# A change to a kernel

A Trainium2 kernel in raw Bass. Each change is traced through the code before it is run; then its result is given, and at the end why.

## The reference

~~~python
import numpy as np
import jax
import jax.numpy as jnp
def _softmax(x, axis=-1):
    return jax.nn.softmax(x, axis=axis)
def _gelu(x):
    return jax.nn.gelu(x, approximate=True)
def _silu(x):
    return jax.nn.silu(x)
def _sigmoid(x):
    return jax.nn.sigmoid(x)
def _layernorm(x, axis=-1, eps=1e-05):
    m = jnp.mean(x, axis=axis, keepdims=True)
    v = jnp.var(x, axis=axis, keepdims=True)
    return (x - m) / jnp.sqrt(v + eps)
def _scatter_add(tgt, idx, src, axis=0):
    return tgt.at[idx].add(src)
def _segment_sum(src, seg, n):
    return jax.ops.segment_sum(src, seg, n)
kernel_name = 'mk_recurrent_d1_jaxref_r8_49a0fe'
def setup_inputs(seed: int=0):
    np.random.seed(seed)
    _w = jnp.asarray
    def _L0_attn_setup():
        import jax, jax.numpy as jnp
        import numpy as np
        EMBED = 128
        HEADS = 16
        SPARSITY = 4
        B, S = (2, 256)
        def _mask(seq_len):
            i = jnp.arange(seq_len)[:, None]
            j = jnp.arange(seq_len)[None, :]
            upper = j > i
            return upper | upper & ((j - i) % SPARSITY != 0)
        key = jax.random.key(seed)
        k0, k1, k2, k3, k4 = jax.random.split(key, 5)
        E = EMBED
        x = jax.random.normal(k0, (B, S, E), jnp.float32)
        in_proj_w = jax.random.normal(k1, (3 * E, E), jnp.float32) * E ** (-0.5)
        in_proj_b = jax.random.normal(k2, (3 * E,), jnp.float32) * 0.02
        out_proj_w = jax.random.normal(k3, (E, E), jnp.float32) * E ** (-0.5)
        out_proj_b = jax.random.normal(k4, (E,), jnp.float32) * 0.02
        return {'x': x, 'in_proj_w': in_proj_w, 'in_proj_b': in_proj_b, 'out_proj_w': out_proj_w, 'out_proj_b': out_proj_b}
    _L0_attn_in = _L0_attn_setup()
    def _L0_ffn_setup():
        import jax, jax.numpy as jnp
        import numpy as np
        from jax import lax
        B, L, D, E, K, DFF = (4, 256, 128, 8, 2, 256)
        key = jax.random.key(seed)
        k1, k2, k3, k4, k5 = jax.random.split(key, 5)
        s = 0.02
        return {'x': jax.random.normal(k1, (B, L, D), dtype=jnp.float32), 'Wr': jax.random.normal(k2, (D, E), dtype=jnp.float32) * s, 'Wg': jax.random.normal(k3, (E, D, DFF), dtype=jnp.float32) * s, 'Wu': jax.random.normal(k4, (E, D, DFF), dtype=jnp.float32) * s, 'Wd': jax.random.normal(k5, (E, DFF, D), dtype=jnp.float32) * s}
    _L0_ffn_in = _L0_ffn_setup()
    _d = {'L0_attn_x': _L0_attn_in['x'], 'L0_attn_in_proj_w': _L0_attn_in['in_proj_w'], 'L0_attn_in_proj_b': _L0_attn_in['in_proj_b'], 'L0_attn_out_proj_w': _L0_attn_in['out_proj_w'], 'L0_attn_out_proj_b': _L0_attn_in['out_proj_b'], 'L0_ffn_Wr': _L0_ffn_in['Wr'], 'L0_ffn_Wg': _L0_ffn_in['Wg'], 'L0_ffn_Wu': _L0_ffn_in['Wu'], 'L0_ffn_Wd': _L0_ffn_in['Wd']}
    _x0 = _d['L0_attn_x']
    _d['L0_attn_x'] = jax.random.normal(jax.random.fold_in(jax.random.key(seed), 1), (2, 1024, 128), dtype=_x0.dtype)
    del _x0
    return _d
def reference(L0_attn_x, L0_attn_in_proj_w, L0_attn_in_proj_b, L0_attn_out_proj_w, L0_attn_out_proj_b, L0_ffn_Wr, L0_ffn_Wg, L0_ffn_Wu, L0_ffn_Wd):
    def _L0_attn_ref(x, in_proj_w, in_proj_b, out_proj_w, out_proj_b):
        import jax, jax.numpy as jnp
        import numpy as np
        EMBED = 128
        HEADS = 16
        SPARSITY = 4
        B, S = (2, 256)
        def _mask(seq_len):
            i = jnp.arange(seq_len)[:, None]
            j = jnp.arange(seq_len)[None, :]
            upper = j > i
            return upper | upper & ((j - i) % SPARSITY != 0)
        b, s, e = x.shape
        h = HEADS
        d = e // h
        qkv = x @ in_proj_w.T + in_proj_b
        q, k, v = jnp.split(qkv, 3, axis=-1)
        q = q.reshape(b, s, h, d)
        k = k.reshape(b, s, h, d)
        v = v.reshape(b, s, h, d)
        scores = jnp.einsum('bqhd,bkhd->bhqk', q, k) * d ** (-0.5)
        scores = jnp.where(_mask(s)[None, None], -jnp.inf, scores)
        attn = jax.nn.softmax(scores, axis=-1)
        ctx = jnp.einsum('bhqk,bkhd->bqhd', attn, v).reshape(b, s, e)
        return ctx @ out_proj_w.T + out_proj_b
    def _L0_ffn_ref(x, Wr, Wg, Wu, Wd):
        import jax, jax.numpy as jnp
        import numpy as np
        from jax import lax
        B, L, D, E, K, DFF = (4, 256, 128, 8, 2, 256)
        Bq, Lq, Dq = x.shape
        T = Bq * Lq
        xf = x.reshape(T, Dq)
        probs = jax.nn.softmax(xf @ Wr, axis=-1)
        k_vals, k_ids = lax.top_k(probs, K)
        k_w = k_vals / jnp.sum(k_vals, axis=-1, keepdims=True)
        combine = jnp.zeros((T, probs.shape[-1]), dtype=x.dtype)
        combine = combine.at[jnp.arange(T)[:, None], k_ids].add(k_w)
        def step(acc, params):
            wg, wu, wd, ce = params
            h = jax.nn.relu(xf @ wg) * (xf @ wu)
            return (acc + ce[:, None] * (h @ wd), None)
        acc0 = jnp.zeros((T, Dq), dtype=x.dtype)
        out, _ = lax.scan(step, acc0, (Wg, Wu, Wd, combine.T))
        return out.reshape(Bq, Lq, Dq)
    x = L0_attn_x
    xn = _layernorm(x, axis=-1)
    s = _L0_attn_ref(xn, L0_attn_in_proj_w, L0_attn_in_proj_b, L0_attn_out_proj_w, L0_attn_out_proj_b)
    g = _silu(_L0_ffn_ref(xn, L0_ffn_Wr, L0_ffn_Wg, L0_ffn_Wu, L0_ffn_Wd))
    x = x + s * g
    return x
_drawn_inputs = setup_inputs
def setup_inputs(seed=0):
    import zlib
    import numpy as np
    out = dict(_drawn_inputs(seed))
    spreads = {}
    factors = {'L0_attn_in_proj_w': 8.0,
     'L0_attn_in_proj_b': 8.0,
     'L0_attn_out_proj_w': 8.0,
     'L0_attn_out_proj_b': 182.482,
     'L0_ffn_Wr': 8.0,
     'L0_ffn_Wg': 8.0,
     'L0_ffn_Wu': 8.0,
     'L0_ffn_Wd': 8.0}
    for name, (base, spread) in spreads.items():
        noise = np.random.default_rng([zlib.crc32(name.encode()), seed]).standard_normal(out[name].shape)
        drawn = base * np.exp(spread * noise) if base else spread * noise
        out[name] = jnp.asarray(drawn.astype(out[name].dtype))
    for name, factor in factors.items():
        out[name] = (out[name] * factor).astype(out[name].dtype)
    return out
~~~

## The kernel

This version passes the check below. Parts that the changes do not touch are left out, as marked.

~~~python
from contextlib import ExitStack
import concourse.bass as bass
from concourse import mybir
F32 = mybir.dt.float32
F32R = mybir.dt.float32r
BF16 = mybir.dt.bfloat16
ALU = mybir.AluOpType
ACT = mybir.ActivationFunctionType
X = mybir.AxisListType.X
P = 128
B, S, E = 2, 1024, 128
H, D = 16, 8
G = 4
GROUPS = H // G
PAIRS = G // 2
UNITS = B * GROUPS
TILES = B * S // P
QB = S // P
CH = 512
CHUNKS = S // CH
EXPERTS, DFF = 8, 256
FC = DFF // P
TOK = B * S // UNITS
Q_PARTS = (0, 0, 0, 1, 1, 2)
K_PARTS = (0, 1, 2, 0, 1, 0)
NT = len(Q_PARTS)
ROWS = NT * D
HALF = P // 2
SLOT = P // G
VW = D + 1
SCALE = float(D) ** -0.5
EPS = 1e-5
MASKED = -1e30
def heads_of_tiles(w):
    return [(0, G)] if w * G <= 2 * CH else [(0, G // 2), (G // 2, G // 2)]
def span_a(qb, kc):
    return min(CH, (qb + 1) * P - kc * CH), kc == qb * P // CH
def span_b(qc, kb):
    q0 = max(qc * CH, kb * P)
    return q0, (qc + 1) * CH - q0, kb * P >= qc * CH
A_TILES = [(qb, kc, h0, nh) for qb in range(QB) for kc in range(qb * P // CH + 1)
           for h0, nh in heads_of_tiles(span_a(qb, kc)[0])]
B_STEPS = [(qc, kb) for qc in range(CHUNKS) for kb in range((qc + 1) * CH // P)]
B_TILES = [(s, h0, nh) for s, at in enumerate(B_STEPS) for h0, nh in heads_of_tiles(span_b(*at)[1])]
NA, NB, NBT = len(A_TILES), len(B_STEPS), len(B_TILES)
LAST_STEP = [max(i for i, (q, _) in enumerate(B_STEPS) if q == qc) for qc in range(CHUNKS)]
HOSTED = 11
TURN_STEP = LAST_STEP[0] + 4
NC = EXPERTS * FC
LAG = 3
RING = 4
MAX_SLOT = NA - HOSTED
SILU_AT = (1, 2, 4, 5)
INPUTS_AT = (3, 4, 5, 9, 15)
XP = 4
M_STEPS, SILU_STEPS, CTX_STEPS = 5, 4, 2
M_COLS = 2 * 3 * PAIRS * QB
V_TILES = [(0, 3), (3, 6), (6, 8)]
V_STEPS = 2 * len(V_TILES)
FIRST_ROUND = 13
PIECES = [(0, 4), (4, 8), (8, 16)]
def phase_1_order(first):
    tiles = list(range(0 if first else HOSTED, NA))
    order = []
    if first:
        order += [("max", i) for i in tiles[:FIRST_ROUND]]
        tiles = tiles[FIRST_ROUND:]
# ... lines 68 to 74 left out
def build(nc, x, w_in, b_in, b_in_row, w_out, b_out, w_router, w_gate, w_up, w_down, out):
    q_scr = nc.dram_tensor("q_scratch", (B, P, NT, S), BF16).ap()
    k_scr = nc.dram_tensor("k_scratch", (B, P, NT, S), BF16).ap()
    ce_scr = nc.dram_tensor("combine_scratch", (EXPERTS, B * S), F32).ap()
    ctx = ExitStack()
    with ctx:
        def sb(name, shape, dt=F32):
            return ctx.enter_context(nc.sbuf_tensor(name, shape, dt))
        def sem(name):
            return ctx.enter_context(nc.semaphore(name))
        ps = ctx.enter_context(nc.psum_tensor("ps", [P, 8, CH], F32))
# ... lines 86 to 91 left out
        b_o = sb("b_o", [P, 1])
        w_hi = [sb(f"w_hi{i}", [P, EXPERTS * DFF], F32R) for i in range(3)]
        w_lo = [sb(f"w_lo{i}", [P, EXPERTS * DFF], F32R) for i in range(3)]
        ident = sb("ident", [P, P])
        ident_h = sb("ident_h", [P, P], BF16)
        mask_q = sb("mask_q", [P, P], BF16)
        mask_k = sb("mask_k", [P, P], BF16)
        rank = sb("rank", [P, EXPERTS])
        ones_rows = sb("ones_rows", [3, 2 * S], BF16)
        q_a = sb("q_a", [P, PAIRS, S], BF16)
        k_a = sb("k_a", [P, PAIRS, 2, S], BF16)
        q_b = sb("q_b", [P, PAIRS, S], BF16)
        k_b = sb("k_b", [P, PAIRS, 2, S], BF16)
        v_all = sb("v_all", [P, UNITS, QB, G, VW])
        v_b = sb("v_b", [P, QB, G, VW])
# ... lines 107 to 109 left out
        xw_lo = sb("xw_lo", [P, EXPERTS, TOK], F32R)
        xc_hi = sb("xc_hi", [P, TOK], F32R)
        xc_lo = sb("xc_lo", [P, TOK], F32R)
        early = sb("early", [P, 3 * S])
        hid_hi = sb("hid_hi", [P, RING, TOK], F32R)
        hid_lo = sb("hid_lo", [P, RING, TOK], F32R)
        probs = sb("probs", [P, 2, G, CH])
        mx = sb("mx", [P, CHUNKS, 2, PAIRS, QB])
        top_m = sb("top_m", [P, 2, PAIRS, QB])
        m_rest = sb("m_rest", [P, 2, PAIRS, QB])
        m_parts = sb("m_parts", [P, 2, 3, PAIRS, QB], BF16)
        m_t = sb("m_t", [M_COLS, P], BF16)
        rsum = sb("rsum", [P, 4, G])
        ctx_n = sb("ctx_n", [P, UNITS, QB, G * D])
        ctx_row = sb("ctx_row", [P, TILES, E])
        g_t = sb("g_t", [P, B * S])
        stat = sb("stat", [P, 8, TILES])
        warm = sb("warm", [P, 2])
        rt = sb("rt", [P, 8, TILES, EXPERTS])
        rs = sb("rs", [P, 8, TILES])
        ce_t = sb("ce_t", [P, P])
        parts_0 = early[:, :].bitcast(BF16).rearrange("p (i r s) -> p i r s", i=2, r=3)
        hid = early[:, 0:RING * TOK].rearrange("p (r t) -> p r t", t=TOK)
        gate = early[:, 4 * TOK:6 * TOK].rearrange("p (r t) -> p r t", t=TOK)
        silu_b = early[:, 6 * TOK:9 * TOK].rearrange("p (r t) -> p r t", t=TOK)
        raw_t = early[:, 9 * TOK:9 * TOK + CH]
        x_cur = early[:, 9 * TOK + CH:10 * TOK + CH]
        w_raw = [ctx_n[:, :, :, :].rearrange("p u t e -> p (u t e)"), g_t[:, :],
                 ctx_row[:, :, :].rearrange("p t e -> p (t e)")]
        pool_of = probs[:, :, :, :].rearrange("p a g c -> p (a g c)")
        centre = [pool_of[:, 0:S], pool_of[:, 3 * S:4 * S]]
        parts_1 = pool_of[:, 0:3 * S].bitcast(BF16).rearrange("p (i r s) -> p i r s", i=2, r=3)
        parts = [parts_0, parts_1]
        square = ce_b[:, :, :].rearrange("p e t -> p (e t)")
        rest = xw[:, :, :].rearrange("p (r e) t -> p r (e t)", r=4)
        xw_f = xw[:, :, :].rearrange("p e t -> p (e t)")
        ctx_t, y_t = xw_f[:, 0:CH], xw_f[:, CH:2 * CH]
# ... lines 147 to 155 left out
        masks_ready = sem("masks_ready")
# ... lines 157 to 160 left out
        pool_step = sem("pool_step")
# ... lines 162 to 198 left out
        a_reduced = sem("a_reduced")
# ... lines 200 to 206 left out
        hid_lo_ready = sem("hid_lo_ready")
        ffn_done = sem("ffn_done")
        ez_done = sem("ez_done")
        silu_step = sem("silu_step")
        b_scored = sem("b_scored")
        exp_done = sem("exp_done")
        pv_done = sem("pv_done")
        raw_copied = sem("raw_copied")
        raw_turned = sem("raw_turned")
        ctx_step = sem("ctx_step")
        ctx_gathered = sem("ctx_gathered")
        ctx_turned = sem("ctx_turned")
        ctxt_ready = sem("ctxt_ready")
# ... lines 220 to 224 left out
        block = ctx.enter_context(nc.Block())
        def gu_bank(s):
            return (2 if s in (12, 13) else 4) + s % 2
        def tile_view(bank, nh, w):
            if nh == G:
                return ps[:, bank:bank + 2, :].rearrange("p a c -> p (a c)")[:, 0:G * w]\
                    .rearrange("p (h w) -> p h w", w=w)
            return ps[:, bank:bank + 2, 0:w]
        def part(k, r):
            c, i = k // 2, k % 2
            return parts[c // CHUNKS][:, i, r, (c % CHUNKS) * CH:(c % CHUNKS + 1) * CH]
        def centre_of(i):
            t0, t1 = PIECES[i]
            b = t0 // QB
            return centre[b][:, (t0 - b * QB) * E:(t1 - b * QB) * E]
        def vr_place(t0, t1):
            w = E + EXPERTS
            k = (0, 1, 6)[t0 // 3]
            return ps[:, k, 0:(t1 - t0) * w].rearrange("p (t w) -> p t w", w=w)
        def qk_bank(k):
            return 2 + 2 * (k % 2) + k // 2 % 2
        @block.sync
        def _(sp):
            xv = x.rearrange("b (t p) e -> p (b t) e", p=P)
            def load_x(i):
                t0, t1 = PIECES[i]
                sp.dma_start(x_sb[:, t0:t1, :], xv[:, t0:t1, :]).then_inc(x_loaded[i], 16)
# ... lines 252 to 262 left out
            def store_part(b, i, rows, run, done):
                first, count = (0, 3, 5)[run], (3, 2, 1)[run]
                src = (parts[b][rows, 0, run:run + 1, :].to_broadcast([rows.stop - rows.start, count, S])
                       if i == 0 else parts[b][rows, 1, 0:count, :])
                sp.dma_start((q_scr, k_scr)[i][b, rows, first:first + count, :], src).then_inc(done, 16)
            q_u = q_scr.rearrange("b (g a c d) t s -> (b g) c (d t) a s", g=GROUPS, a=PAIRS, c=2)
            k_u = k_scr.rearrange("b (g a c d) t s -> (b g) c (d t) a s", g=GROUPS, a=PAIRS, c=2)
            def load_qk(q_to, k_to, n, done):
                for hh in range(2):
                    r = slice(hh * HALF, hh * HALF + ROWS)
                    sp.dma_start(q_to[r, :, :], q_u[n, hh]).then_inc(done, 16)
                    sp.dma_start(k_to[r, :, hh, :], k_u[n, hh]).then_inc(done, 16)
            def load_ce(n):
                src = ce_scr[:, bass.ts(n, TOK)].unsqueeze(0).to_broadcast([P, EXPERTS, TOK])
                sp.dma_start(ce_b[:, :, :], src).then_inc(ce_loaded, 16)
            def load_x_cur(n):
                sp.dma_start(x_cur, xn_t[:, bass.ts(n, TOK)]).then_inc(x_cur_loaded, 16)
            def load_b(n):
                load_qk(q_b, k_b, n, b_loaded)
                sp.dma_start(v_b[:, :, :, :].rearrange("p k g s -> p (k g s)"),
                             v_flat[:, bass.ts(n, QB * G * VW)]).then_inc(b_loaded, 16)
            def load_m(n):
                sp.wait_ge(m_copied, n + 1)
                for hh in range(2):
                    r = hh * HALF + ROWS
                    sp.dma_start(q_b[r:r + 3, :, :].rearrange("r a (b q) -> r a b q", q=P),
                                 m_t[hh * M_COLS // 2:(hh + 1) * M_COLS // 2, :]).then_inc(m_loaded, 16)
# ... lines 290 to 323 left out
            sp.wait_ge(scr_others, 16 * NT)
            sp.wait_ge(a_scored, NA)
            load_qk(q_a, k_a, 1, a_loaded)
            load_m(0)
            def unit_loads(n, following):
                sp.wait_ge(weighted, n * XP)
                load_ce(n)
                load_x_cur(n)
                sp.wait_ge(pv_done, n * NB)
                load_b(n)
                if following:
                    sp.wait_ge(a_scored, n * NA + NA)
                    load_qk(q_a, k_a, n + 1, a_loaded)
                load_m(n)
# ... lines 338 to 343 left out
                sp.dma_start(ov[:, 4 * c:4 * c + 4, :], o_sb[c % 2].rearrange("p (t e) -> p t e", e=E))\
                  .then_inc(stored[c % 2], 16)
            for i in range(2):
                sp.wait_ge(stored[i], 16 * B * CHUNKS // 2)
        @block.gpsimd
        def _(pool):
            for m in (ident, ident_h, mask_q):
                nc.gpsimd.memset(m[:, :], 0.0)
            nc.gpsimd.memset(mask_k[:, :], 0.0).then_inc(pool_step, 1)
            pool.wait_ge(pool_step, 1)
            for m in (ident, ident_h):
                nc.gpsimd.affine_select(out=m[:, :], in_=m[:, :], compare_op=ALU.not_equal, fill=1.0, base=0,
                                        pattern=[[-1, P]], channel_multiplier=1)
            nc.gpsimd.affine_select(out=mask_q[:, :], in_=mask_q[:, :], compare_op=ALU.is_ge, fill=MASKED, base=0,
                                    pattern=[[-1, P]], channel_multiplier=1)
            nc.gpsimd.affine_select(out=mask_k[:, :], in_=mask_k[:, :], compare_op=ALU.is_ge, fill=MASKED,
                                    base=0, pattern=[[1, P]], channel_multiplier=-1).then_inc(masks_ready, 1)
            nc.gpsimd.memset(ones_rows[:, :], 1.0).then_inc(ones_ready, 1)
            nc.gpsimd.memset(q_a[:, :, :].bitcast(F32), 0.0).then_inc(zero_ready, 1)
            nc.gpsimd.memset(k_a[:, :, :, :].bitcast(F32), 0.0).then_inc(zero_ready, 1)
            t = slice(PIECES[-1][0] * E, PIECES[-1][1] * E)
            xc = centre_of(len(PIECES) - 1).rearrange("p (t e) -> p t e", e=E)
            pool.wait_ge(x_loaded[-1], 16)
            pool.wait_ge(mean_ready, 1)
            nc.gpsimd.tensor_tensor(xc, x_sb[:, PIECES[-1][0]:, :],
                                    stat[:, 0, PIECES[-1][0]:].unsqueeze(2).to_broadcast([P, xc.shape[1], E]),
                                    ALU.subtract).then_inc(centred_last, 1)
            pool.wait_ge(centred_last, 1)
            nc.gpsimd.tensor_tensor(square[:, t], centre_of(len(PIECES) - 1), centre_of(len(PIECES) - 1), ALU.mult).then_inc(squared_last, 1)
            def low_parts(b):
                for k in range(4 * b, 4 * b + 4):
                    pool.wait_ge(mid_ready, k + 1)
                    nc.gpsimd.tensor_tensor(part(k, 2), rest[:, k % 4, :], part(k, 1), ALU.subtract)\
                      .then_inc(low_ready, 1)
            def weights_low(i):
                pool.wait_ge(w_hi_ready, i + 1)
                nc.gpsimd.tensor_tensor(w_lo[i][:, :], w_raw[i], w_hi[i][:, :].bitcast(F32), ALU.subtract)\
                  .then_inc(w_lo_ready, 1)
# ... lines 382 to 384 left out
            weights_low(2)
            nc.gpsimd.memset(q_b[:, :, :].bitcast(F32), 0.0).then_inc(zero_ready, 1)
            nc.gpsimd.memset(k_b[:, :, :, :].bitcast(F32), 0.0).then_inc(zero_ready, 1)
            low_parts(1)
            def piece(i):
                return slice(i * EXPERTS // XP, (i + 1) * EXPERTS // XP)
            def weigh_inputs(i, x_of):
                nc.gpsimd.tensor_tensor(xw[:, piece(i), :], ce_b[:, piece(i), :],
                                        x_of.unsqueeze(1).to_broadcast([P, EXPERTS // XP, TOK]), ALU.mult)\
                  .then_inc(weighted, 1)
            def low_tokens(n, x_of):
                pool.wait_ge(x_hi_ready, n * (XP + 1) + 1)
                nc.gpsimd.tensor_tensor(xc_lo[:, :], x_of, xc_hi[:, :].bitcast(F32), ALU.subtract)\
                  .then_inc(x_lo_ready, 1)
            def low_inputs(n, i):
                pool.wait_ge(x_hi_ready, n * (XP + 1) + i + 2)
                nc.gpsimd.tensor_tensor(xw_lo[:, piece(i), :], xw[:, piece(i), :],
                                        xw_hi[:, piece(i), :].bitcast(F32), ALU.subtract)\
                  .then_inc(x_lo_ready, 1)
            def hidden_low(n, s):
                pool.wait_ge(hid_hi_ready, n * NC + s + 1)
                nc.gpsimd.tensor_tensor(hid_lo[:, s % RING, :], hid[:, s % RING, :],
                                        hid_hi[:, s % RING, :].bitcast(F32), ALU.subtract)\
                  .then_inc(hid_lo_ready, 1)
            x_first = xn_t[:, 0:TOK]
            pool.wait_ge(low_ready, 4 * B)
            pool.wait_ge(ce_loaded, 16)
            weigh_inputs(0, x_first)
            low_tokens(0, x_first)
# ... lines 414 to 416 left out
            for s in range(NC):
                if s in (2, 6):
                    weigh_inputs(s // 4 + 2, x_first)
                if s in (4, 8):
                    low_inputs(0, s // 4 + 1)
                hidden_low(0, s)
            with pool.Fori(1, UNITS) as n:
                pool.wait_ge(gu_done, n * NC)
                pool.wait_ge(ce_loaded, n * 16 + 16)
                pool.wait_ge(x_cur_loaded, n * 16)
                weigh_inputs(0, x_cur)
                low_tokens(n, x_cur)
                for i in range(XP):
                    if i + 1 < XP:
                        weigh_inputs(i + 1, x_cur)
                    low_inputs(n, i)
                for s in range(NC):
                    hidden_low(n, s)
        @block.scalar
        def _(act):
            def squares(i):
                t = slice(PIECES[i][0] * E, PIECES[i][1] * E)
                act.wait_ge(centred, i + 1)
                nc.scalar.activation(square[:, t], centre_of(i), ACT.Square).then_inc(squared, 1)
            def deviation(i):
                t = slice(*PIECES[i])
                act.wait_ge(var_ready, i + 1)
                nc.scalar.activation(stat[:, 2, t], stat[:, 1, t], ACT.Sqrt).then_inc(sd_ready, 1)
            def turned_x(c):
                act.wait_ge(xn_turned, (1, 2, 4, 3)[c])
                nc.scalar.activation(xn_t[:, c * CH:(c + 1) * CH], ps[:, 6 + c % 2, :], ACT.Copy).then_inc(xnt_ready, 1)
            def high(k):
                if k == 0:
                    act.wait_ge(proj_loaded, 48)
                act.wait_ge(qk_done, k + 1)
                nc.scalar.activation(part(k, 0), ps[:, qk_bank(k), :], ACT.Identity, bias=b_qk[:, k % 2:k % 2 + 1])\
                  .then_inc(high_ready, 1)
            def mid(k):
                act.wait_ge(rest_ready, k + 1)
                nc.scalar.activation(part(k, 1), rest[:, k % 4, :], ACT.Copy).then_inc(mid_ready, 1)
            def weights_high(i):
                act.wait_ge(w_loaded[i], 16)
                nc.scalar.activation(w_hi[i][:, :], w_raw[i], ACT.Copy).then_inc(w_hi_ready, 1)
# ... lines 460 to 490 left out
            def hidden_high(n, s):
                act.wait_ge(hid_ready, n * NC + s + 1)
                nc.scalar.activation(hid_hi[:, s % RING, :], hid[:, s % RING, :], ACT.Copy)\
                  .then_inc(hid_hi_ready, 1)
            def inputs_high(n, i, first=False):
                if i == 0:
                    if not first:
                        act.wait_ge(x_cur_loaded, n * 16)
                    nc.scalar.activation(xc_hi[:, :], xn_t[:, 0:TOK] if first else x_cur, ACT.Copy).then_inc(x_hi_ready, 1)
                else:
                    e = slice((i - 1) * EXPERTS // XP, i * EXPERTS // XP)
                    act.wait_ge(weighted, n * XP + i)
                    nc.scalar.activation(xw_hi[:, e, :], xw[:, e, :], ACT.Copy).then_inc(x_hi_ready, 1)
            def phase_1(n, first):
                order = phase_1_order(first)
                turn_at = order.index(("maxima", 0))
                for at, (what, s) in enumerate(order):
                    if what == "ffn":
                        if first and s == 0:
                            for k in range(3):
                                inputs_high(n, k, True)
                        act.wait_ge(gu_done, n * NC + s + 1)
                        nc.scalar.activation(gate[:, s % 2, :], ps[:, gu_bank(s), 0:TOK], ACT.Relu)\
                          .then_inc(relu_done, 1)
                        if s >= 1:
                            hidden_high(n, s - 1)
                        if first and s in (3, 7):
                            inputs_high(n, s // 4 + 3, True)
                    if at == turn_at + 3:
                        act.wait_ge(m_turned, n + 1)
                        nc.scalar.activation(m_t[:, :], ps[0:M_COLS, 6, 0:P // 2].bitcast(BF16), ACT.Copy)\
                          .then_inc(m_copied, 1)
                hidden_high(n, NC - 1)
            def phase_2(n, following):
                for i, (s, h0, nh) in enumerate(B_TILES):
                    w = span_b(*B_STEPS[s])[1]
                    act.wait_ge(b_scored, n * NBT + i + 1)
                    nc.scalar.activation(probs[:, s % 2, h0:h0 + nh, 0:w],
                                         tile_view(2 * (i % 2), nh, w), ACT.Exp, scale=SCALE).then_inc(exp_done, 1)
                    if following is not None and i in INPUTS_AT:
                        inputs_high(following, INPUTS_AT.index(i))
                    if i == 3:
                        act.wait_ge(ffn_done, n + 1)
                        nc.scalar.activation(silu_b[:, 0, :], ps[:, 7, 0:TOK], ACT.Exp, scale=-1.0)\
                          .then_inc(ez_done, 1)
# ... lines 536 to 545 left out
            def link(ins):
                steps[0] += 1
                ins.then_inc(dve_step, 1)
                dve.wait_ge(dve_step, steps[0])
# ... lines 550 to 562 left out
            def variance(i):
                t = slice(*PIECES[i])
                if i < len(PIECES) - 1:
                    dve.wait_ge(squared, i + 1)
                else:
                    dve.wait_ge(squared_last, 1)
                link(nc.vector.tensor_reduce(stat[:, 1, t], square_t[:, t, :], X, ALU.add))
                nc.vector.tensor_scalar(stat[:, 1, t], stat[:, 1, t], 1.0 / E, EPS, ALU.mult, ALU.add)\
                  .then_inc(var_ready, 1)
# ... lines 572 to 582 left out
            def rest_of(k):
                if k == 0:
                    dve.wait_ge(proj_loaded, 48)
                dve.wait_ge(high_ready, k + 1)
                if k >= 4:
                    dve.wait_ge(low_ready, k - 3)
                nc.vector.scalar_tensor_tensor(out=rest[:, k % 4, :], in0=ps[:, qk_bank(k), :],
                                               scalar=b_qk[:, k % 2:k % 2 + 1], in1=part(k, 0),
                                               op0=ALU.add, op1=ALU.subtract).then_inc(rest_ready, 1)
# ... lines 592 to 602 left out
            def wide(a):
                return a.unsqueeze(2).to_broadcast([P, TILES, EXPERTS])
# ... lines 605 to 613 left out
                def first_of(v, top, eq, key, at, mask):
                    link(nc.vector.tensor_tensor(rt[:, eq, :, :], v, wide(rs[:, top, :]), ALU.is_equal))
                    link(nc.vector.tensor_tensor(rt[:, key, :, :], rt[:, eq, :, :], rank_w, ALU.mult))
                    link(nc.vector.tensor_reduce(rs[:, at, :], rt[:, key, :, :], X, ALU.max))
                    link(nc.vector.tensor_tensor(rt[:, mask, :, :], rt[:, key, :, :], wide(rs[:, at, :]),
                                                 ALU.is_equal))
# ... lines 620 to 653 left out
            def raw_copy(n, qc):
                dve.wait_ge(pv_done, n * NB + LAST_STEP[qc] + 1)
                nc.vector.tensor_copy(raw_t, ps[:, 6, :]).then_inc(raw_copied, 1)
            def ctx_norm(n, qc):
                at = n * CHUNKS + qc
                dve.wait_ge(raw_turned, at + 1)
                raw = ps[:, 7, :].rearrange("p (t g s) -> p t g s", t=4, s=SLOT)
                nc.vector.reciprocal(rsum[:, :, :], raw[:, :, :, D]).then_inc(ctx_step, 1)
                dve.wait_ge(ctx_step, at * CTX_STEPS + 1)
                nc.vector.tensor_tensor(
                    ctx_f[:, bass.ts(n, QB * G * D)].rearrange("p (t g d) -> p t g d", g=G, d=D)[:, 4 * qc:4 * qc + 4],
                    raw[:, :, :, 0:D], rsum[:, :, :].unsqueeze(3).to_broadcast([P, 4, G, D]), ALU.mult)\
                  .then_inc(ctx_step, 1)
            def reduce_tile(n, i, bank):
                qb, kc, h0, nh = A_TILES[i]
                w, _ = span_a(qb, kc)
                dve.wait_ge(a_scored, n * NA + i + 1)
                src = tile_view(bank, nh, w).rearrange("p (a c) w -> p a c w", c=2)
                dst = mx[:, kc, :, h0 // 2:(h0 + nh) // 2, qb].rearrange("p c a -> p a c")
                nc.vector.tensor_reduce(dst, src, X, ALU.max).then_inc(a_reduced, 1)
            def hidden(n, s):
                dve.wait_ge(relu_done, n * NC + s + 1)
                nc.vector.tensor_tensor(hid[:, s % RING, :], gate[:, s % 2, :], ps[:, gu_bank(s), TOK:2 * TOK],
                                        ALU.mult).then_inc(hid_ready, 1)
# ... lines 678 to 706 left out
            def gather(c):
                b, t0 = c // CHUNKS, (c % CHUNKS) * 4
                dve.wait_ge(ctx_step, ((b * GROUPS + GROUPS - 1) * CHUNKS + c % CHUNKS + 1) * CTX_STEPS)
                nc.vector.tensor_copy(
                    ctx_row[:, 4 * c:4 * c + 4, :].rearrange("p t (g e) -> p t g e", g=GROUPS),
                    ctx_n[:, b * GROUPS:(b + 1) * GROUPS, t0:t0 + 4, :].rearrange("p g t e -> p t g e"))\
                  .then_inc(ctx_gathered, 1)
            def turned_ctx(c):
                dve.wait_ge(ctx_turned, c + 1)
                nc.vector.tensor_copy(ctx_t, ps[:, 4 + 3 * c % 2, :]).then_inc(ctxt_ready, 1)
            def gated(c):
                dve.wait_ge(proj_done, c + 1)
                if c == 0:
                    dve.wait_ge(out_loaded, 32)
                dve.wait_ge(silu_step, ((c + 1) * CH // TOK) * SILU_STEPS)
                nc.vector.scalar_tensor_tensor(out=y_t, in0=ps[:, 4 + (3 * c + 1) % 2, :], scalar=b_o[:, 0:1],
                                               in1=g_t[:, c * CH:(c + 1) * CH], op0=ALU.add, op1=ALU.mult)\
                  .then_inc(y_ready, 1)
            def residual(c):
                dve.wait_ge(y_turned, c + 1)
                if c >= 2:
                    dve.wait_ge(stored[c % 2], 16 * (c // 2))
                nc.vector.tensor_tensor(o_sb[c % 2], ps[:, 4 + 3 * c % 2, :],
                                        x_sb[:, 4 * c:4 * c + 4, :].rearrange("p t e -> p (t e)"), ALU.add)\
                  .then_inc(o_ready, 1)
            def phase_1(n, first):
                for at, (what, i) in enumerate(phase_1_order(first)):
                    if what == "max":
                        reduce_tile(n, i, 2 * (i % 2))
                    elif what == "ffn":
                        hidden(n, i)
                    else:
                        split_max(n)
                    if not first and at == 1:
                        ctx_norm(n - 1, CHUNKS - 1)
            def phase_2(n, following):
                for s in range(HOSTED):
                    reduce_tile(following, s, 4)
                    if s == LAST_STEP[0]:
                        raw_copy(n, 0)
                    if s == TURN_STEP:
                        ctx_norm(n, 0)
                    if s in SILU_AT:
                        silu(n, SILU_AT.index(s))
                raw_copy(n, CHUNKS - 1)
# ... lines 752 to 778 left out
        def _(pe):
            def turn_x(c):
                pe.wait_ge(xn_ready, min(c, len(PIECES) - 1) + 1)
                if c >= 2:
                    pe.wait_ge(xnt_ready, 2)
                for t in range(4):
                    mm = nc.tensor.transpose(ps[:, 6 + c % 2, t * P:(t + 1) * P],
                                             centre[c // CHUNKS][:, c % CHUNKS * CH + t * E:c % CHUNKS * CH + (t + 1) * E],
                                             ident[:, :])
                mm.then_inc(xn_turned, 1)
            def project_qk(c):
                pe.wait_ge(xnt_ready, c + 1)
                for k in (2 * c, 2 * c + 1):
                    if k >= 4:
                        pe.wait_ge(rest_ready, k - 3)
                    nc.tensor.matmul(ps[:, qk_bank(k), :], w_in_sb[:, (k % 2) * E:(k % 2 + 1) * E],
                                     xn_t[:, c * CH:(c + 1) * CH], start=True, stop=True).then_inc(qk_done, 1)
            def project_v(b):
                for j, (t0, t1) in enumerate(V_TILES):
                    if b:
                        pe.wait_ge(v_ready, 2 * j + 2)
                    for t in range(t0, t1):
                        mm = nc.tensor.matmul(vr_place(t0, t1)[:, t - t0, :],
                                              xn_t[:, b * S + t * P:b * S + (t + 1) * P], w_in_sb[:, 2 * E:],
                                              start=True, stop=True)
                    mm.then_inc(v_done, 1)
# ... lines 805 to 821 left out
            def three(out_ap, hi, lo, x_hi, x_lo, start=True, stop=True):
                nc.tensor.matmul(out_ap, hi, x_hi, start=start, stop=False)
                nc.tensor.matmul(out_ap, hi, x_lo, start=False, stop=False)
                return nc.tensor.matmul(out_ap, lo, x_hi, start=False, stop=stop)
            def gate_up(n, s):
                e, c = s // FC, s % FC
                if c == 0 and e % (EXPERTS // XP) == 0:
                    pe.wait_ge(x_lo_ready, n * (XP + 1) + e * XP // EXPERTS + 2)
                f = slice(e * DFF + c * P, e * DFF + (c + 1) * P)
                k = gu_bank(s)
                before = [t for t in range(s) if gu_bank(t) == k]
                if before:
                    pe.wait_ge(hid_ready, n * NC + before[-1] + 1)
                three(ps[:, k, 0:TOK], w_hi[0][:, f], w_lo[0][:, f], xc_hi[:, :], xc_lo[:, :])
                three(ps[:, k, TOK:2 * TOK], w_hi[1][:, f], w_lo[1][:, f], xw_hi[:, e, :], xw_lo[:, e, :])\
                    .then_inc(gu_done, 1)
            def down(n, s):
                pe.wait_ge(hid_lo_ready, n * NC + s + 1)
                f = slice(s * E, (s + 1) * E)
                mm = three(ps[:, 7, 0:TOK], w_hi[2][:, f], w_lo[2][:, f], hid_hi[:, s % RING, :],
                           hid_lo[:, s % RING, :], start=(s == 0), stop=(s == NC - 1))
                if s == NC - 1:
                    mm.then_inc(ffn_done, 1)
            def score(bank, h0, nh, w, stationary, moving, mask_at, mask):
                view = tile_view(bank, nh, w)
                for h in range(nh):
                    mm = nc.tensor.matmul(view[:, h, :], stationary(h0 + h), moving(h0 + h),
                                          start=True, stop=mask_at is None)
                    if mask_at is not None:
                        mm = nc.tensor.matmul(view[:, h, mask_at:mask_at + P], ident_h[:, :], mask[:, :],
                                              start=False, stop=True)
                return mm
            def score_a(n, i, bank):
                qb, kc, h0, nh = A_TILES[i]
                w, diagonal = span_a(qb, kc)
                score(bank, h0, nh, w, lambda h: q_a[:, h // 2, qb * P:(qb + 1) * P],
                      lambda h: k_a[:, h // 2, h % 2, kc * CH:kc * CH + w],
                      w - P if diagonal else None, mask_q).then_inc(a_scored, 1)
            def score_b(n, i):
                s, h0, nh = B_TILES[i]
                q0, w, diagonal = span_b(*B_STEPS[s])
                kb = B_STEPS[s][1]
                if i >= 2:
                    pe.wait_ge(exp_done, n * NBT + i - 1)
                score(2 * (i % 2), h0, nh, w, lambda h: k_b[:, h // 2, h % 2, kb * P:(kb + 1) * P],
                      lambda h: q_b[:, h // 2, q0:q0 + w], 0 if diagonal else None, mask_k).then_inc(b_scored, 1)
            def weigh(n, s):
                qc, kb = B_STEPS[s]
                w = span_b(qc, kb)[1]
                tiles = max(i for i, t in enumerate(B_TILES) if t[0] == s) + 1
                pe.wait_ge(exp_done, n * NBT + tiles)
                if kb == 0 and qc:
                    pe.wait_ge(raw_copied, n * CHUNKS + qc)
                for g in range(G):
                    mm = nc.tensor.matmul(ps[SLOT * g:SLOT * g + VW, 6, CH - w:CH], v_b[:, kb, g, :],
                                          probs[:, s % 2, g, 0:w], start=(kb == 0), stop=(s == LAST_STEP[qc]))
                mm.then_inc(pv_done, 1)
            def turn_raw(n, qc):
                pe.wait_ge(raw_copied, n * CHUNKS + qc + 1)
                for t in range(4):
                    mm = nc.tensor.transpose(ps[:, 7, t * P:(t + 1) * P], raw_t[:, t * P:(t + 1) * P], ident[:, :])
                mm.then_inc(raw_turned, 1)
            def turn_max(n):
                pe.wait_ge(m_step, n * M_STEPS + M_STEPS)
                nc.tensor.transpose(ps[0:M_COLS, 6, 0:P // 2].bitcast(BF16),
                                    m_parts[:, :, :, :, :].rearrange("p c r a q -> p (c r a q)"),
                                    ident_h[:, :]).then_inc(m_turned, 1)
            def phase_1(n, first):
                order = phase_1_order(first)
                turn_at = order.index(("maxima", 0)) + 2
                for at, (what, i) in enumerate(order):
                    if what == "max":
                        if i >= (0 if first else HOSTED) + 2:
                            pe.wait_ge(a_reduced, n * NA + i - 1)
                        score_a(n, i, 2 * (i % 2))
                    elif what == "ffn":
                        if i == 12:
                            pe.wait_ge(a_reduced, n * NA + NA)
                        if first and i == 0:
                            pe.wait_ge(w_lo_ready, 2)
                        if first or i:
                            gate_up(n, i)
                        if first and i == LAG:
                            pe.wait_ge(w_lo_ready, 3)
                        if not first and i == 1:
                            turn_raw(n - 1, CHUNKS - 1)
                        if not first and i == LAG:
                            pe.wait_ge(ctx_step, n * CHUNKS * CTX_STEPS)
                        if i >= LAG:
                            down(n, i - LAG)
                    if at == turn_at:
                        turn_max(n)
            def phase_2(n, beside, closing=None):
                pe.wait_ge(b_loaded, n * 80 + 80)
                pe.wait_ge(m_loaded, n * 32 + 32)
                tile = 0
                for s in range(NB):
                    while tile < NBT and B_TILES[tile][0] == s:
                        score_b(n, tile)
                        if s == 0:
                            down(n, NC - LAG + tile)
                        tile += 1
                    if s == 0:
                        down(n, NC - 1)
                    if s >= 1:
                        weigh(n, s - 1)
                    if s == TURN_STEP:
                        pe.wait_ge(silu_step, n * SILU_STEPS + SILU_STEPS)
                        turn_raw(n, 0)
                    beside(s)
                if closing:
                    closing()
                weigh(n, NB - 1)
            def hosted(following):
                def beside(s):
                    if s == 0:
                        pe.wait_ge(a_loaded, following * 64 + 64)
                    if s < HOSTED:
                        if s >= 1:
                            pe.wait_ge(a_reduced, following * NA + s)
                        score_a(following, s, 4)
                return beside
            def first_step(following):
                def closing():
                    pe.wait_ge(a_reduced, following * NA + HOSTED)
                    gate_up(following, 0)
                return closing
            def turn_ctx(c):
                pe.wait_ge(ctx_gathered, c + 1)
                for t in range(4):
                    mm = nc.tensor.transpose(ps[:, 4 + 3 * c % 2, t * P:(t + 1) * P], ctx_row[:, 4 * c + t, :],
                                             ident[:, :])
                mm.then_inc(ctx_turned, 1)
            def project(c):
                pe.wait_ge(ctxt_ready, c + 1)
                if c == 0:
                    pe.wait_ge(out_loaded, 32)
                else:
                    pe.wait_ge(o_ready, c)
                nc.tensor.matmul(ps[:, 4 + (3 * c + 1) % 2, :], w_out_sb[:, :], ctx_t, start=True, stop=True)\
                  .then_inc(proj_done, 1)
            def turn_y(c):
                pe.wait_ge(y_ready, c + 1)
                for t in range(4):
                    mm = nc.tensor.transpose(ps[:, 4 + 3 * c % 2, t * P:(t + 1) * P], y_t[:, t * P:(t + 1) * P],
                                             ident[:, :])
                mm.then_inc(y_turned, 1)
            pe.wait_ge(rest_ready, 4 * B)
            pe.wait_ge(a_loaded, 64)
            phase_1(0, True)
            pe.wait_ge(ones_placed, 32)
            with pe.Fori(1, UNITS) as n:
                phase_2(n - 1, hosted(n), first_step(n))
                phase_1(n, False)
            output = {1: (turn_ctx, 0), 2: (project, 0), 3: (turn_y, 0), 4: (turn_ctx, 1), 5: (project, 1),
                      7: (turn_y, 1), 9: (turn_ctx, 2), 10: (project, 2), 11: (turn_y, 2)}
            def output_beside(s):
                if s in output:
                    step, c = output[s]
                    step(c)
# ... lines 982 to 986 left out
def kernel(L0_attn_x, L0_attn_in_proj_w, L0_attn_in_proj_b, L0_attn_out_proj_w, L0_attn_out_proj_b,
# ... lines 988 to 1006 left out
    args = [nc.dram_tensor(n, a.shape, mb.dt.from_np(a.dtype), kind="ExternalInput").ap() for n, a in arrays.items()]
    out = nc.dram_tensor("out", (B, S, E), mb.dt.float32, kind="ExternalOutput").ap()
# ... lines 1009 to 1012 left out
~~~

## The check

Each version is built for the chip and then run in the instruction-level simulator with its race detector on. The run must end, and the outputs must be finite and agree with the reference within bounds. A version can fail by a data race, a semaphore race, a deadlock, NaN or inf, wrong values, a read of memory that it has not written, or a refusal by the build. The simulator fills memory that was never written with NaN and refuses most reads of bytes that still belong to an earlier tile. The race detector takes semaphore waits and drains, with what follows from them, as order. Queue order serves between TensorE's matmuls and transposes, except in the row-tile case below; on another engine it does not order a compute instruction's write after an earlier compute instruction's read, whatever the distance. It also counts as data races, when nothing orders them, two engines on one PSUM bank and 32-partition quadrant, reads included; two matmuls from different row tiles of one tiling mode into one bank and quadrant; and two Pool instructions in which different Q7 cores both read or both write the same 16 partitions, the cores being counted from each operand's start partition. A wait on an engine's compute instruction covers its earlier compute instructions. Most reads of SBUF or PSUM bytes last written under another tensor's name are refused, padding included.

## Change 1, to the kernel above

~~~diff
--- before.py
+++ after.py
@@ -50,6 +50,9 @@
 LAG = 3
 RING = 4
 MAX_SLOT = NA - HOSTED
+SLOTS = 3
+B_LAG = SLOTS - 1
+DIAGONAL = [s for s, at in enumerate(B_STEPS) if span_b(*at)[2]]
 SILU_AT = (1, 2, 4, 5)
 INPUTS_AT = (3, 4, 5, 9, 15)
 XP = 4
@@ -95,9 +98,7 @@
         ident = sb("ident", [P, P])
         ident_h = sb("ident_h", [P, P], BF16)
         mask_q = sb("mask_q", [P, P], BF16)
-        mask_k = sb("mask_k", [P, P], BF16)
         rank = sb("rank", [P, EXPERTS])
-        ones_rows = sb("ones_rows", [3, 2 * S], BF16)
         q_a = sb("q_a", [P, PAIRS, S], BF16)
         k_a = sb("k_a", [P, PAIRS, 2, S], BF16)
         q_b = sb("q_b", [P, PAIRS, S], BF16)
@@ -113,7 +114,7 @@
         early = sb("early", [P, 3 * S])
         hid_hi = sb("hid_hi", [P, RING, TOK], F32R)
         hid_lo = sb("hid_lo", [P, RING, TOK], F32R)
-        probs = sb("probs", [P, 2, G, CH])
+        probs = sb("probs", [P, SLOTS, G, CH])
         mx = sb("mx", [P, CHUNKS, 2, PAIRS, QB])
         top_m = sb("top_m", [P, 2, PAIRS, QB])
         m_rest = sb("m_rest", [P, 2, PAIRS, QB])
@@ -125,7 +126,6 @@
         g_t = sb("g_t", [P, B * S])
         stat = sb("stat", [P, 8, TILES])
         warm = sb("warm", [P, 2])
-        rt = sb("rt", [P, 8, TILES, EXPERTS])
         rs = sb("rs", [P, 8, TILES])
         ce_t = sb("ce_t", [P, P])
         parts_0 = early[:, :].bitcast(BF16).rearrange("p (i r s) -> p i r s", i=2, r=3)
@@ -137,6 +137,8 @@
         w_raw = [ctx_n[:, :, :, :].rearrange("p u t e -> p (u t e)"), g_t[:, :],
                  ctx_row[:, :, :].rearrange("p t e -> p (t e)")]
         pool_of = probs[:, :, :, :].rearrange("p a g c -> p (a g c)")
+        rt = pool_of[:, 4 * S:5 * S].rearrange("p (r t e) -> p r t e", t=TILES, e=EXPERTS)
+        ones_rows = pool_of[0:3, 5 * S:6 * S].bitcast(BF16)
         centre = [pool_of[:, 0:S], pool_of[:, 3 * S:4 * S]]
         parts_1 = pool_of[:, 0:3 * S].bitcast(BF16).rearrange("p (i r s) -> p i r s", i=2, r=3)
         parts = [parts_0, parts_1]
@@ -210,6 +212,7 @@
         silu_step = sem("silu_step")
         b_scored = sem("b_scored")
         exp_done = sem("exp_done")
+        cut_done = sem("cut_done")
         pv_done = sem("pv_done")
         raw_copied = sem("raw_copied")
         raw_turned = sem("raw_turned")
@@ -347,17 +350,15 @@
                 sp.wait_ge(stored[i], 16 * B * CHUNKS // 2)
         @block.gpsimd
         def _(pool):
-            for m in (ident, ident_h, mask_q):
+            for m in (ident, ident_h):
                 nc.gpsimd.memset(m[:, :], 0.0)
-            nc.gpsimd.memset(mask_k[:, :], 0.0).then_inc(pool_step, 1)
+            nc.gpsimd.memset(mask_q[:, :], 0.0).then_inc(pool_step, 1)
             pool.wait_ge(pool_step, 1)
             for m in (ident, ident_h):
                 nc.gpsimd.affine_select(out=m[:, :], in_=m[:, :], compare_op=ALU.not_equal, fill=1.0, base=0,
                                         pattern=[[-1, P]], channel_multiplier=1)
             nc.gpsimd.affine_select(out=mask_q[:, :], in_=mask_q[:, :], compare_op=ALU.is_ge, fill=MASKED, base=0,
-                                    pattern=[[-1, P]], channel_multiplier=1)
-            nc.gpsimd.affine_select(out=mask_k[:, :], in_=mask_k[:, :], compare_op=ALU.is_ge, fill=MASKED,
-                                    base=0, pattern=[[1, P]], channel_multiplier=-1).then_inc(masks_ready, 1)
+                                    pattern=[[-1, P]], channel_multiplier=1).then_inc(masks_ready, 1)
             nc.gpsimd.memset(ones_rows[:, :], 1.0).then_inc(ones_ready, 1)
             nc.gpsimd.memset(q_a[:, :, :].bitcast(F32), 0.0).then_inc(zero_ready, 1)
             nc.gpsimd.memset(k_a[:, :, :, :].bitcast(F32), 0.0).then_inc(zero_ready, 1)
@@ -420,18 +421,32 @@
                 if s in (4, 8):
                     low_inputs(0, s // 4 + 1)
                 hidden_low(0, s)
+            def cut(n, s):
+                tiles = max(i for i, t in enumerate(B_TILES) if t[0] == s) + 1
+                block = probs[:, s % SLOTS, :, 0:P]
+                pool.wait_ge(exp_done, n * NBT + tiles)
+                nc.gpsimd.affine_select(out=block, in_=block, compare_op=ALU.is_ge, fill=0.0, base=0,
+                                        pattern=[[0, G], [1, P]], channel_multiplier=-1).then_inc(cut_done, 1)
             with pool.Fori(1, UNITS) as n:
                 pool.wait_ge(gu_done, n * NC)
                 pool.wait_ge(ce_loaded, n * 16 + 16)
                 pool.wait_ge(x_cur_loaded, n * 16)
                 weigh_inputs(0, x_cur)
+                cut(n - 1, DIAGONAL[0])
+                cut(n - 1, DIAGONAL[1])
                 low_tokens(n, x_cur)
+                cut(n - 1, DIAGONAL[2])
+                cut(n - 1, DIAGONAL[3])
                 for i in range(XP):
                     if i + 1 < XP:
                         weigh_inputs(i + 1, x_cur)
                     low_inputs(n, i)
+                for s in DIAGONAL[4:]:
+                    cut(n - 1, s)
                 for s in range(NC):
                     hidden_low(n, s)
+            for s in DIAGONAL:
+                cut(UNITS - 1, s)
         @block.scalar
         def _(act):
             def squares(i):
@@ -525,7 +540,7 @@
                 for i, (s, h0, nh) in enumerate(B_TILES):
                     w = span_b(*B_STEPS[s])[1]
                     act.wait_ge(b_scored, n * NBT + i + 1)
-                    nc.scalar.activation(probs[:, s % 2, h0:h0 + nh, 0:w],
+                    nc.scalar.activation(probs[:, s % SLOTS, h0:h0 + nh, 0:w],
                                          tile_view(2 * (i % 2), nh, w), ACT.Exp, scale=SCALE).then_inc(exp_done, 1)
                     if following is not None and i in INPUTS_AT:
                         inputs_high(following, INPUTS_AT.index(i))
@@ -842,7 +857,7 @@
                            hid_lo[:, s % RING, :], start=(s == 0), stop=(s == NC - 1))
                 if s == NC - 1:
                     mm.then_inc(ffn_done, 1)
-            def score(bank, h0, nh, w, stationary, moving, mask_at, mask):
+            def score(bank, h0, nh, w, stationary, moving, mask_at=None, mask=None):
                 view = tile_view(bank, nh, w)
                 for h in range(nh):
                     mm = nc.tensor.matmul(view[:, h, :], stationary(h0 + h), moving(h0 + h),
@@ -859,22 +874,25 @@
                       w - P if diagonal else None, mask_q).then_inc(a_scored, 1)
             def score_b(n, i):
                 s, h0, nh = B_TILES[i]
-                q0, w, diagonal = span_b(*B_STEPS[s])
+                q0, w, _ = span_b(*B_STEPS[s])
                 kb = B_STEPS[s][1]
                 if i >= 2:
                     pe.wait_ge(exp_done, n * NBT + i - 1)
                 score(2 * (i % 2), h0, nh, w, lambda h: k_b[:, h // 2, h % 2, kb * P:(kb + 1) * P],
-                      lambda h: q_b[:, h // 2, q0:q0 + w], 0 if diagonal else None, mask_k).then_inc(b_scored, 1)
+                      lambda h: q_b[:, h // 2, q0:q0 + w]).then_inc(b_scored, 1)
             def weigh(n, s):
                 qc, kb = B_STEPS[s]
                 w = span_b(qc, kb)[1]
                 tiles = max(i for i, t in enumerate(B_TILES) if t[0] == s) + 1
-                pe.wait_ge(exp_done, n * NBT + tiles)
+                if s in DIAGONAL:
+                    pe.wait_ge(cut_done, n * len(DIAGONAL) + DIAGONAL.index(s) + 1)
+                else:
+                    pe.wait_ge(exp_done, n * NBT + tiles)
                 if kb == 0 and qc:
                     pe.wait_ge(raw_copied, n * CHUNKS + qc)
                 for g in range(G):
                     mm = nc.tensor.matmul(ps[SLOT * g:SLOT * g + VW, 6, CH - w:CH], v_b[:, kb, g, :],
-                                          probs[:, s % 2, g, 0:w], start=(kb == 0), stop=(s == LAST_STEP[qc]))
+                                          probs[:, s % SLOTS, g, 0:w], start=(kb == 0), stop=(s == LAST_STEP[qc]))
                 mm.then_inc(pv_done, 1)
             def turn_raw(n, qc):
                 pe.wait_ge(raw_copied, n * CHUNKS + qc + 1)
@@ -899,7 +917,7 @@
                             pe.wait_ge(a_reduced, n * NA + NA)
                         if first and i == 0:
                             pe.wait_ge(w_lo_ready, 2)
-                        if first or i:
+                        if first or i >= B_LAG:
                             gate_up(n, i)
                         if first and i == LAG:
                             pe.wait_ge(w_lo_ready, 3)
@@ -923,15 +941,16 @@
                         tile += 1
                     if s == 0:
                         down(n, NC - 1)
-                    if s >= 1:
-                        weigh(n, s - 1)
+                    if s >= B_LAG:
+                        weigh(n, s - B_LAG)
                     if s == TURN_STEP:
                         pe.wait_ge(silu_step, n * SILU_STEPS + SILU_STEPS)
                         turn_raw(n, 0)
                     beside(s)
-                if closing:
-                    closing()
-                weigh(n, NB - 1)
+                for i in range(B_LAG):
+                    if closing:
+                        closing(i)
+                    weigh(n, NB - B_LAG + i)
             def hosted(following):
                 def beside(s):
                     if s == 0:
@@ -941,10 +960,11 @@
                             pe.wait_ge(a_reduced, following * NA + s)
                         score_a(following, s, 4)
                 return beside
-            def first_step(following):
-                def closing():
-                    pe.wait_ge(a_reduced, following * NA + HOSTED)
-                    gate_up(following, 0)
+            def first_steps(following):
+                def closing(i):
+                    if i == 0:
+                        pe.wait_ge(a_reduced, following * NA + HOSTED)
+                    gate_up(following, i)
                 return closing
             def turn_ctx(c):
                 pe.wait_ge(ctx_gathered, c + 1)
@@ -971,7 +991,7 @@
             phase_1(0, True)
             pe.wait_ge(ones_placed, 32)
             with pe.Fori(1, UNITS) as n:
-                phase_2(n - 1, hosted(n), first_step(n))
+                phase_2(n - 1, hosted(n), first_steps(n))
                 phase_1(n, False)
             output = {1: (turn_ctx, 0), 2: (project, 0), 3: (turn_y, 0), 4: (turn_ctx, 1), 5: (project, 1),
                       7: (turn_y, 1), 9: (turn_ctx, 2), 10: (project, 2), 11: (turn_y, 2)}
~~~

### Trace

1. The diff in order.
   - Constants: SLOTS = 3, B_LAG = 2, DIAGONAL.
   - `mask_k`, `ones_rows` and `rt` go as tensors. `probs` grows from 2 to 3 slots, and `rt` and `ones_rows` become views of its columns 4S:5S and 5S:6S.
   - Semaphore `cut_done` is added.
   - Pool: three memsets and three selects instead of four each, plus `cut`, in the loop and after it.
   - ACT: the Exp writes slot `s % SLOTS`.
   - PE: `score_b` loses its mask matmul, `weigh` waits on `cut_done` for diagonal steps and lags by two, and two `gate_up` calls run at the close (banks 4 and 5).

2. Constants by hand. B_STEPS has qc 0 with kb 0..3 (s 0..3) and qc 1 with kb 0..7 (s 4..11), so NB = 12. The widths are 512, 384, 256, 128, then 512 four times, then 512, 384, 256, 128. Tiles per step are 2,2,1,1,2,2,2,2,2,2,1,1, so NBT = 20. DIAGONAL = [0,1,2,3,8,9,10,11], eight entries.

3. Space. The third slot adds 4*512*4 = 8192 bytes per partition. Removed are 256 (`mask_k`), 4096 (`ones_rows`) and 8*16*8*4 = 4096 (`rt`), so the net is -256. `pool_of` has 6144 = 6S columns. `rt` needs 1024 and `ones_rows` 2048 BF16 = 1024 F32 columns, so both fit. `parts_1` ends at 3S and `centre[1]` at 4S, so nothing overlaps.

4. Do the views die before slot 2 is written? Its first Exp is at s = 2 of `phase_2(0)`, behind `b_scored`. PE passes `pe.wait_ge(ones_placed, 32)` first, so the reads counted there are over. The router is partly left out; if it precedes the DVE work of phase 1, the `m_step` wait in `turn_max` covers it. The handle is `probs` throughout, so no foreign name arises.

5. Removed Pool memset. `pool_step` now hangs on the `mask_q` memset, the last of three, and Pool waits for it before the selects. `masks_ready` moves to the last remaining select and so covers the others.

6. Slot reuse: can Exp(s) overwrite what `weigh(s-3)` still reads? At step s-1, PE issues `weigh(n, s - 1 - 2)` before `score_b` of step s. The ACT wait on `b_scored` therefore covers that earlier matmul. For s = 3, `weigh(0)` is issued at step 2. Across units, s = 0 reuses slot 0 of s = 9, and the closing loop weighs 10 and 11 before the next phase. No write meets a live read.

7. `cut` ordering. It waits `exp_done >= n*20 + tiles`: 2, 4, 5, 6, 16, 18, 19, 20. Every head of the step is then written, and each width is at least P, so columns 0:P exist. `weigh` waits n*8 + index + 1, and all eight increments come from Pool in DIAGONAL order. Pool's operand is SBUF F32, so no PSUM rule is touched.

8. Does Pool deadlock? `low_tokens(n)` sits after cuts 0 and 1 and needs ACT's `inputs_high` at tile 3. Tile 3 is scored at s = 1, before `weigh(0)` at s = 2. Cuts 2 and 3 need tiles 4 and 5. At tile 5 ACT increments `exp_done`, then waits `weighted n*4+2`, which Pool supplies after cut 3: no cycle. `low_inputs(n, 3)` needs tile 15, in s = 8, where PE has needed only cuts 0..3. Cut 8 is first required at s = 10.

9. DVE against the longer lag. `raw_copy(n, 0)` comes after `reduce_tile(3)` and needs `weigh(3)`, now at s = 5. PE at s = 4 waits for a_reduced 4 tiles, already given. At s = 5, `weigh(3)` precedes the wait for the fifth. `weigh(4)` at s = 6 waits for the copy, and `turn_raw` at s = 7 follows. For the last unit, DVE's order beside `turn_ctx(1)` at s = 4 is left out, so whether it waits on `pv_done` too early is not settled here.

10. Closing. `gate_up(n, 0)` waits on the HOSTED reductions and `x_lo_ready n*5+2`; Pool gives that without cuts 8..11. `gate_up(n, 1)` uses bank 5, covered by the same reduction wait, and e = 0 needs no new input. Phase 1 skips i = 0 and 1, so `gu_done` still counts 16 per unit.

11. Mask geometry. On a diagonal step q0 = kb*P. The partition is the key and the free index the query. Pattern [1, P] with multiplier -1 and base 0 keeps q - k >= 0, the same triangle as `mask_k`. The final values inside the block are right if the select discards what it masks.

12. What does Exp see now? Formerly MASKED entered PSUM before the Exp and gave 0. Now the upper triangle reaches `ACT.Exp, scale=SCALE` raw. The rows of `q_b` filled from `m_t` subtract a maximum taken in phase A, and that maximum is causal because `score_a` adds `mask_q`. For k > q nothing bounds score minus maximum by zero.

13. Size of that excess. Normalised x has unit variance, and in_proj_w has deviation 8/sqrt(128), so q and k entries have deviation about 8. A dot over D = 8 has deviation 64*sqrt(8) = 181, times SCALE = 64. For query 0 the subtracted maximum is the single score of key 0. The largest of 127 later keys in the block is typically about 2.5*64 = 160 above zero. The difference often passes 88.7, where fp32 exp overflows. With 2 batches, 16 heads and 8 diagonal blocks this is met many times. The Trainium skill's ScalarE page says exp overflows far positive and maps +Inf to +Inf.

14. Does anything catch it before it exists? `cut` follows the Exp and writes 0.0 over those places, so PE reads finite numbers and the output could be right. The inf nevertheless stands in `probs` between Exp and cut, and is read by Pool. The check names NaN or inf as failing on the way as well. Nothing clamps the Exp input.

15. Weighing. Ordering, slots and counts close on the printed lines; the last unit's DVE order remains open. The overflow is met at the first Exp tiles of `phase_2(0)` on every schedule, before any other candidate. The one doubt is whether an inf that the select later erases counts. The forecast is inf on the way.

Verdict before the run: it produces NaN or inf (chance of passing: 38 in 100).

### Result

The version produced NaN or inf.

~~~text
NonfiniteError: dt.float32@ps_set:[[4096, 128], [1, 1024]]_acted has 319 nonfinite elements, 0.243377685546875%
~~~

## Trying a fix

Steps 12 to 14 found it: the NonfiniteError names 319 elements of `ps_set` as `_acted`, which fits the Exp of raw upper-triangle scores. The repair must bound that Exp's argument; ScalarE does it, sparing the mask matmuls. Off-diagonal tiles are wholly causal and `score_a` keeps `mask_q`.

~~~diff
--- before.py
+++ after.py
@@ -54,4 +54,5 @@
 B_LAG = SLOTS - 1
 DIAGONAL = [s for s, at in enumerate(B_STEPS) if span_b(*at)[2]]
+CLAMPED = [i for i, t in enumerate(B_TILES) if t[0] in DIAGONAL]
 SILU_AT = (1, 2, 4, 5)
 INPUTS_AT = (3, 4, 5, 9, 15)
@@ -214,4 +215,5 @@
         exp_done = sem("exp_done")
         cut_done = sem("cut_done")
+        clamp_done = sem("clamp_done")
         pv_done = sem("pv_done")
         raw_copied = sem("raw_copied")
@@ -541,6 +543,18 @@
                     w = span_b(*B_STEPS[s])[1]
                     act.wait_ge(b_scored, n * NBT + i + 1)
-                    nc.scalar.activation(probs[:, s % SLOTS, h0:h0 + nh, 0:w],
-                                         tile_view(2 * (i % 2), nh, w), ACT.Exp, scale=SCALE).then_inc(exp_done, 1)
+                    view = tile_view(2 * (i % 2), nh, w)
+                    if s in DIAGONAL:
+                        nc.scalar.activation(view[:, :, 0:P], view[:, :, 0:P], ACT.Relu, scale=-1.0)\
+                          .then_inc(clamp_done, 1)
+                        act.wait_ge(clamp_done, n * len(CLAMPED) + CLAMPED.index(i) + 1)
+                        ex = nc.scalar.activation(probs[:, s % SLOTS, h0:h0 + nh, 0:P], view[:, :, 0:P],
+                                                  ACT.Exp, scale=-SCALE)
+                        if w > P:
+                            ex = nc.scalar.activation(probs[:, s % SLOTS, h0:h0 + nh, P:w], view[:, :, P:w],
+                                                      ACT.Exp, scale=SCALE)
+                    else:
+                        ex = nc.scalar.activation(probs[:, s % SLOTS, h0:h0 + nh, 0:w], view, ACT.Exp,
+                                                  scale=SCALE)
+                    ex.then_inc(exp_done, 1)
                     if following is not None and i in INPUTS_AT:
                         inputs_high(following, INPUTS_AT.index(i))
~~~

Relu of the negated score, then Exp with `-SCALE`, gives exp(SCALE * min(x, 0)), at most 1; causal scores lose only rounding above zero. `clamp_done` counts 12 per unit, and `exp_done` still counts 20, on each tile's last Exp. The clamp works in place in PSUM, so no space is added. The main risk is what the overflow hid: the last unit's left-out DVE order against the two-step lag, or a race over the new `probs` views. Chance of passing: 72 in 100.

The patched version passed the check.

The passing run confirms the bounded Exp and the lag of two with the cuts kept; the patched version was not run on a chip. The patch cures the fault: every Exp argument on the masked triangle is now at most zero before `cut` erases the result. In exchange it adds one ScalarE pass over the first P columns of each head in every diagonal tile, a wait on `clamp_done`, and a split Exp where `w > P`. No other printed Exp needs the same mend.

## Why change 1 failed

The rule is the check's, as its message shows: nonfinite elements in the result of this ACTIVATE fail the run, even if a later instruction would erase them. Before the change the mask matmul added `MASKED` (-1e30) in PSUM ahead of the Exp, which then gave 0. For a chip the matter is unclear: if the select replaces rather than multiplies, PE would read finite numbers. That was not run.

The trace in hindsight. Steps 12 and 13 decided it. Recounted: NBT 20, the cut waits 2, 4, 5, 6, 16, 18, 19, 20, and the net space of -256 bytes. Step 14 says that the check names inf on the way; the printed check names NaN or inf without saying where. Step 15's doubt, whether an inf later erased counts, is settled by the message: it does. Step 9's doubt about the last unit's DVE order and step 4's about the router rested on left-out lines. The patched version keeps the lag, slots, views and cuts, so its completed run bears out steps 6 to 8 and clears both doubts in this check.

To carry over. When a mask moves from before an Exp to after it, check that the subtracted maximum still bounds every score the Exp reads, the discarded ones included, and size the excess against about 88.7 from the input scales.
